# A change to a kernel

A Trainium2 kernel in Tile for eight cores. Each change is traced through the code before it is run; then its result is given, and at the end why.

## The reference

~~~python
import numpy as np
import jax
import jax.numpy as jnp
def _softmax(x, axis=-1):
    return jax.nn.softmax(x, axis=axis)
def _gelu(x):
    return jax.nn.gelu(x, approximate=True)
def _silu(x):
    return jax.nn.silu(x)
def _sigmoid(x):
    return jax.nn.sigmoid(x)
def _layernorm(x, axis=-1, eps=1e-05):
    m = jnp.mean(x, axis=axis, keepdims=True)
    v = jnp.var(x, axis=axis, keepdims=True)
    return (x - m) / jnp.sqrt(v + eps)
def _scatter_add(tgt, idx, src, axis=0):
    return tgt.at[idx].add(src)
def _segment_sum(src, seg, n):
    return jax.ops.segment_sum(src, seg, n)
kernel_name = 'mk_vit_tower_cls_d1_tok_img1024_r4_6f9102'
def setup_float32(seed: int=0):
    np.random.seed(seed)
    _w = jnp.asarray
    def _rec_inputs():
        import jax
        import jax.numpy as jnp
        _rk = jax.random.key(0)
        x = jax.random.uniform(jax.random.fold_in(_rk, 1), (16, 3, 256, 256), jnp.float32, 0.0, 1)
        cls_tok = 0.02 * jax.random.normal(jax.random.fold_in(_rk, 5), (1, 1, 256), jnp.float32)
        return (x, cls_tok)
    x, cls_tok = _rec_inputs()
    def _L0_tok_setup():
        import jax, jax.numpy as jnp
        import numpy as np
        _GRAY_W = (0.2989, 0.587, 0.114)
        key = jax.random.key(0)
        x = jax.random.uniform(key, (32, 3, 256, 256), dtype=jnp.float32)
        sx = jnp.array([[-3.0, 0.0, 3.0], [-10.0, 0.0, 10.0], [-3.0, 0.0, 3.0]], dtype=jnp.float32)
        scharr = jnp.stack([sx, sx.T])[:, None, :, :]
        return {'x': x, 'scharr': scharr}
    _L0_tok_all = _L0_tok_setup()
    _L0_tok_in = {k: v for k, v in _L0_tok_all.items() if k in ('scharr',)}
    del _L0_tok_all
    def _L0_attn_setup():
        import jax, jax.numpy as jnp
        import numpy as np
        KEY_DIM = 256
        SCALE = KEY_DIM ** (-0.5)
        key = jax.random.key(0)
        k1, k2, k3, k4 = jax.random.split(key, 4)
        B, S, E = (4, 512, 256)
        x = jax.random.normal(k1, (B, S, E), dtype=jnp.float32)
        WQ = jax.random.normal(k2, (KEY_DIM, E), dtype=jnp.float32) * E ** (-0.5)
        WK = jax.random.normal(k3, (KEY_DIM, E), dtype=jnp.float32) * E ** (-0.5)
        WV = jax.random.normal(k4, (KEY_DIM, E), dtype=jnp.float32) * E ** (-0.5)
        return {'x': x, 'WQ': WQ, 'WK': WK, 'WV': WV}
    _L0_attn_all = _L0_attn_setup()
    _L0_attn_in = {k: v for k, v in _L0_attn_all.items() if k in ('WQ', 'WK', 'WV')}
    del _L0_attn_all
    def _L0_ffn_setup():
        import jax, jax.numpy as jnp
        import numpy as np
        B, SEQ, DIM = (2, 1024, 256)
        E, S = (8, 128)
        HID = 4 * DIM
        SCALE = DIM ** 0.5
        def rmsnorm(x, gamma):
            n = jnp.linalg.norm(x, axis=-1, keepdims=True)
            return x / jnp.maximum(n, 1e-12) * SCALE * gamma
        key = jax.random.key(0)
        ks = jax.random.split(key, 4)
        w_init = lambda k, shape: jax.random.normal(k, shape, dtype=jnp.float32) * 0.02
        return {'x': jax.random.normal(ks[0], (B, SEQ, DIM), dtype=jnp.float32), 'norm_gamma': jnp.ones((DIM,), jnp.float32), 'slot_norm_gamma': jnp.ones((DIM,), jnp.float32), 'slot_embeds': jax.random.normal(ks[1], (E, S, DIM), dtype=jnp.float32), 'w1': w_init(ks[2], (E, DIM, HID)), 'b1': jnp.zeros((E, HID), jnp.float32), 'w2': w_init(ks[3], (E, HID, DIM)), 'b2': jnp.zeros((E, DIM), jnp.float32)}
    _L0_ffn_all = _L0_ffn_setup()
    _L0_ffn_in = {k: v for k, v in _L0_ffn_all.items() if k in ('norm_gamma', 'slot_norm_gamma', 'slot_embeds', 'w1', 'b1', 'w2', 'b2')}
    del _L0_ffn_all
    return {'x': x, 'cls_tok': cls_tok, 'L0_tok_scharr': _L0_tok_in['scharr'], 'L0_attn_WQ': _L0_attn_in['WQ'], 'L0_attn_WK': _L0_attn_in['WK'], 'L0_attn_WV': _L0_attn_in['WV'], 'L0_ffn_norm_gamma': _L0_ffn_in['norm_gamma'], 'L0_ffn_slot_norm_gamma': _L0_ffn_in['slot_norm_gamma'], 'L0_ffn_slot_embeds': _L0_ffn_in['slot_embeds'], 'L0_ffn_w1': _L0_ffn_in['w1'], 'L0_ffn_b1': _L0_ffn_in['b1'], 'L0_ffn_w2': _L0_ffn_in['w2'], 'L0_ffn_b2': _L0_ffn_in['b2']}
def reference_float32(x, cls_tok, L0_tok_scharr, L0_attn_WQ, L0_attn_WK, L0_attn_WV, L0_ffn_norm_gamma, L0_ffn_slot_norm_gamma, L0_ffn_slot_embeds, L0_ffn_w1, L0_ffn_b1, L0_ffn_w2, L0_ffn_b2):
    import jax
    import jax.numpy as jnp
    def _L0_tok_ref(x, scharr):
        import jax, jax.numpy as jnp
        import numpy as np
        _GRAY_W = (0.2989, 0.587, 0.114)
        w = jnp.asarray(_GRAY_W, dtype=x.dtype)
        gray = jnp.einsum('bchw,c->bhw', x, w)[:, None]
        edges = jax.lax.conv_general_dilated(gray, scharr, window_strides=(1, 1), padding='SAME', dimension_numbers=('NCHW', 'OIHW', 'NCHW'))
        abs_edges = jnp.sqrt(jnp.square(edges))
        edge = abs_edges.sum(axis=1) / 2
        return edge
    def _L0_attn_ref(x, WQ, WK, WV):
        import jax, jax.numpy as jnp
        import numpy as np
        KEY_DIM = 256
        SCALE = KEY_DIM ** (-0.5)
        q = jnp.einsum('bse,ke->bsk', x, WQ)
        k = jnp.einsum('bse,ke->bsk', x, WK)
        v = jnp.einsum('bse,ve->bsv', x, WV)
        scores = jnp.einsum('bsk,btk->bst', q, k) * SCALE
        masked = jnp.where(jnp.tril(scores) == 0, -jnp.inf, scores)
        attn = jax.nn.softmax(masked, axis=-1)
        return jnp.einsum('bst,btv->bsv', attn, v)
    def _L0_ffn_ref(x, norm_gamma, slot_norm_gamma, slot_embeds, w1, b1, w2, b2):
        import jax, jax.numpy as jnp
        import numpy as np
        B, SEQ, DIM = (2, 1024, 256)
        E, S = (8, 128)
        HID = 4 * DIM
        SCALE = DIM ** 0.5
        def rmsnorm(x, gamma):
            n = jnp.linalg.norm(x, axis=-1, keepdims=True)
            return x / jnp.maximum(n, 1e-12) * SCALE * gamma
        xn = rmsnorm(x, norm_gamma)
        sn = rmsnorm(slot_embeds, slot_norm_gamma)
        logits = jnp.einsum('bnd,esd->bnes', xn, sn)
        dispatch = jax.nn.softmax(logits, axis=1)
        b, n, e, s = logits.shape
        combine = jax.nn.softmax(logits.reshape(b, n, e * s), axis=-1)
        slots = jnp.einsum('bnd,bnes->besd', xn, dispatch)
        h = jnp.einsum('besd,edh->besh', slots, w1) + b1[None, :, None, :]
        h = jax.nn.gelu(h, approximate=False)
        eo = jnp.einsum('besh,ehd->besd', h, w2) + b2[None, :, None, :]
        eo = eo.reshape(b, e * s, DIM)
        out = jnp.einsum('bmd,bnm->bnd', eo, combine)
        return out
    h = _L0_tok_ref(x, L0_tok_scharr)
    h = jnp.concatenate([jnp.broadcast_to(cls_tok, (h.shape[0], 1, h.shape[2])), h], axis=1)
    h = h + _L0_attn_ref(_layernorm(h, axis=-1), L0_attn_WQ, L0_attn_WK, L0_attn_WV)
    h = h + _L0_ffn_ref(_layernorm(h, axis=-1), L0_ffn_norm_gamma, L0_ffn_slot_norm_gamma, L0_ffn_slot_embeds, L0_ffn_w1, L0_ffn_b1, L0_ffn_w2, L0_ffn_b2)
    return h
_drawn_inputs = setup_float32
def setup_float32(seed=0):
    import zlib
    import numpy as np
    out = dict(_drawn_inputs(seed))
    spreads = {'L0_ffn_norm_gamma': (1.0, 0.2),
     'L0_ffn_slot_norm_gamma': (1.0, 0.2),
     'L0_ffn_b1': (0.0, 0.658),
     'L0_ffn_b2': (0.0, 0.1)}
    factors = {}
    for name, (base, spread) in spreads.items():
        noise = np.random.default_rng([zlib.crc32(name.encode()), seed]).standard_normal(out[name].shape)
        drawn = base * np.exp(spread * noise) if base else spread * noise
        out[name] = jnp.asarray(drawn.astype(out[name].dtype))
    for name, factor in factors.items():
        out[name] = (out[name] * factor).astype(out[name].dtype)
    return out
def setup_inputs():
    return {k: jnp.asarray(v).astype(jnp.bfloat16) for k, v in setup_float32(0).items()}
def reference(**inputs):
    out = reference_float32(**{k: v.astype(jnp.float32) for k, v in inputs.items()})
    return jax.tree.map(lambda v: v.astype(jnp.bfloat16), out)
~~~

## The kernel

This version passes the check below. Parts that the changes do not touch are left out, as marked.

~~~python
import ml_dtypes
import numpy as np
from concourse import mybir
from concourse.libnrt import PhysicalAddress, get_dma_mask_from_physical, logical_to_physical_core_id
F32 = mybir.dt.float32
BF = mybir.dt.bfloat16
AF = mybir.ActivationFunctionType
OP = mybir.AluOpType
AX = mybir.AxisListType
BIG = 1e30
GS = 1.4308033765436718
def input_shard_spec():
# ... lines 13 to 30 left out
        o.fn, o.cost, o.func, o.bonus = fn, cost, func, bonus
# ... lines 32 to 112 left out
def kernel(tc, ins, outs):
    nc = tc.nc
    V, S, G, T = nc.vector, nc.scalar, nc.gpsimd, nc.tensor
# ... lines 116 to 121 left out
    with tc.sbuf_pool(name="big", bufs=1) as big, tc.psum_pool(name="ps", bufs=1) as psp:
        plan = Plan()
        names = iter(range(100000))
        def sb(shape, dt, name=None):
            return Buf(big, shape, dt, name or f"t{next(names)}")
        def rot(shape, dt, tag, slots):
            return Buf(big, shape, dt, f"{tag}_{next(names)}", tag, slots)
        def pa(shape, dt=F32):
            return Buf(psp, shape, dt, f"pa_{next(names)}", "a", 8)
        def E_(e):
            return {"V": V, "S": S, "G": G}[e]
        def mm(n, cols):
            return {"P": n * max(0.0235, cols * 0.000512) + 0.01}
        def act(cols, extra=0.0):
            return 0.09 + cols * 0.00083 + extra
        def copy(dst, dkey, dap, src, sap, cv, cs, bonus=0.0, w=None):
            def fn(e):
                if e == "V":
                    V.tensor_copy(out=dap(), in_=sap())
                else:
                    S.copy(out=dap(), in_=sap())
            c = {}
            if cv:
                c["V"] = cv
            if cs:
                c["S"] = cs
            plan(c, fn, r=[src], w=w or [(dst, dkey) if dkey is not None else dst], bonus=bonus)
        pos = [1.3]
        def load(buf, fn, kb, key=None):
            def go(e):
# ... lines 152 to 158 stand in the diff
        WQs, WKs, WVs = (rot([128, 2, 256], BF, "n1", 9) for n in ("WQs", "WKs", "WVs"))
        SE, rows, B2B = rot([128, 8, 256], BF, "xw2_", 1), sb([68, 128], BF, "rows"), sb([128, 2048], BF, "B2B")
        W1 = [rot([128, 2, 1024], BF, f"W1_{e}_", 1) for e in range(8)]
# ... lines 162 to 183 stand in the diff
            dma(out=rows[64:66, :], in_=ng_.rearrange("(a p) -> a p", p=128))
            dma(out=rows[66:68, :], in_=sg_.rearrange("(a p) -> a p", p=128))
        load(rows, load_rows, 60)
        for e in range(8):
            load(W1[e], lambda e=e: dma(out=W1[e][:], in_=w1[e].rearrange("(c p) h -> p c h", p=128)), 524)
            load(W2[e], lambda e=e: dma(out=W2[e][:], in_=w2[e].rearrange("(c p) d -> p c d", p=128)), 524)
        load(B2B, lambda: dma(out=B2B[:], in_=b2.rearrange("e d -> (e d)").partition_broadcast(128)), 524)
        ones, half, onef = sb([128, 128], BF, "ones"), sb([128, 8], F32, "half"), sb([128, 1], F32, "onef")
        gray = [sb([128, 2, 258], BF, f"gray{b}") for b in range(2)]
        plan({"V": 0.15}, lambda e: V.memset(ones[:], 1.0), w=[ones], bonus=900)
        plan({"G": 0.2}, lambda e: G.memset(I130[:], 0.0), w=[I130], bonus=900)
        plan({"G": 0.35}, lambda e: G.affine_select(out=I130[:], in_=I130[:], compare_op=OP.not_equal, fill=1.0, base=1,
                                                   pattern=[[-1, 130]], channel_multiplier=1), w=[I130], bonus=900)
        for c in range(3):
            plan({"V": 0.13, "G": 0.3}, lambda e, c=c: E_(e).tensor_scalar(out=wd[:, c, :], in0=I130[:, 1:129], scalar1=gw[c], scalar2=1.0,
                                                                            op0=OP.mult, op1=OP.mult), r=[I130], w=[(wd, c)], bonus=600)
        plan({"V": 0.06}, lambda e: V.memset(half[:], -0.5), w=[half], bonus=800)
        for b in range(2):
            plan({"V": 0.06}, lambda e, b=b: V.memset(gray[b][:, :, 0:1], 0.0), w=[(gray[b], "l")], bonus=700)
            plan({"V": 0.06}, lambda e, b=b: V.memset(gray[b][:, :, 257:258], 0.0), w=[(gray[b], "r")], bonus=700)
        plan({"V": 0.06}, lambda e: V.memset(onef[:], 1.0), w=[onef], bonus=700)
        warm = sb([1, 2], F32, "warm")
        plan({"S": 1.5}, lambda e: S.activation(out=warm[:], in_=half[0:1, 0:2], func=AF.Exp), r=[half], w=[warm], bonus=700)
        pwarm = pa([128, 4, 128])
        NW = 5
        for k in range(NW):
# ... lines 210 to 216 stand in the diff
            r0 = sb([n, k], F32)
            for q, src in enumerate(srcs):
                st = sb([n, 6], F32)
                plan({"V": 0.335}, lambda e, st=st, src=src: V.bn_stats(out=st[:], in_=src[0:n, :]), r=[src], w=[st], bonus=bonus)
                plan({"V": 0.075}, lambda e, st=st, q=q: V.bn_aggr(out=mv[:, q, :], in_=st[:]), r=[st], w=[(mv, q)], bonus=bonus)
            def guard(e):
                if rms:
# ... lines 224 to 230 stand in the diff
                                                               op0=OP.mult, op1=OP.mult), r=[mv, r], w=[nmr], bonus=bonus)
            for q, (src, dst) in enumerate(zip(srcs, dsts)):
                def normalize(e, q=q, src=src, dst=dst):
                    o, i_ = dst[0:n, :], src[0:n, :]
                    if e == "S":
                        S.activation(out=o, in_=i_, func=AF.Identity, scale=r[:, q:q + 1], bias=nmr[:, q:q + 1])
                    else:
                        E_(e).tensor_scalar(out=o, in0=i_, scalar1=r[:, q:q + 1], scalar2=nmr[:, q:q + 1], op0=OP.mult, op1=OP.add)
# ... lines 239 to 245 stand in the diff
            def go(e):
                for dc in range(2):
                    T.matmul(p[:, dc:dc + 1], src[:, dc * 128:(dc + 1) * 128], one(), start=True, stop=True)
            plan(mm(2, 1), go, r=[src, ones, onef], w=[p])
# ... lines 250 to 270 stand in the diff
                def go(e, c=c, ks=ks):
                    for k in ks:
                        T.matmul(pg[:], wd[:, k, :], X[b][:, c], start=k == 0, stop=k == 2)
                plan(mm(len(ks), 512), go, r=[(wd, c), (X[b], c)], w=[pg], bonus=3 - b)
            def gcopy(e):
                o, src = gray[b][:, :, 1:257], pg[:].rearrange("p (i w) -> p i w", i=2)
                if e == "V":
                    V.tensor_scalar(out=o, in0=src, scalar1=1.0 / GS, scalar2=None, op0=OP.mult)
                else:
# ... lines 280 to 306 stand in the diff
                        out=raw[:], in_=pe[:].rearrange("p f w -> p w f"), axis=AX.X, op=OP.add, apply_absolute_value=True),
                        r=[pe], w=[raw], bonus=2)
                else:
                    ab = rot([128, 2, 256], F32, "ab", 2)
                    plan({"S": 0.478}, lambda e, pe=pe, ab=ab: S.activation(out=ab[:], in_=pe[:], func=AF.Abs), r=[pe], w=[ab])
                    plan({"V": 0.331, "G": 0.623}, lambda e, raw=raw, ab=ab: E_(e).tensor_tensor(
                        out=raw[:], in0=ab[:, 0], in1=ab[:, 1], op=OP.add), r=[ab], w=[raw])
                edge[b, i], hn[b, i] = raw, sb([128, 256], BF)
            ln([edge[b, i] for i in range(2)], [hn[b, i] for i in range(2)], 128, False, bonus=2 - 2 * b)
        pA, A = pa([128, 2, 256]), sb([128, 2, 256], BF, "A")
        def proj(e):
            for ec in range(2):
                for kc in range(2):
                    T.matmul(pA[:, ec, :], WQs[:, kc, ec * 128:(ec + 1) * 128], WKs[:, kc, :], start=kc == 0, stop=kc == 1)
        plan(mm(4, 256), proj, r=[WQs, WKs], w=[pA])
        plan({"S": 0.52}, lambda e: S.activation(out=A[:], in_=pA[:], func=AF.Copy, scale=-1.0 / 16.0), r=[pA], w=[A])
        pwv, WVT = pa([128, 2, 256], BF), sb([128, 2, 256], BF, "WVT")
        def wvt(e):
            for vc in range(2):
                for ec in range(2):
                    T.transpose(pwv[:, ec, vc * 128:(vc + 1) * 128], WVs[:, vc, ec * 128:(ec + 1) * 128], ident[:])
        plan(mm(4, 128), wvt, r=[WVs, ident], w=[pwv])
        copy(WVT, None, lambda: WVT[:], pwv, lambda: pwv[:], 0.331, 0.478)
        clsf, hnc = sb([1, 256], F32, "clsf"), pad([128, 256], BF, "hnc")
        plan({"G": 0.336}, lambda e: G.tensor_copy(out=clsf[:], in_=clsr[:]), r=[clsr], w=[clsf])
# ... lines 332 to 334 left out
        Vc, h1c, yc = pad([128, 256], BF, "Vc"), pad([128, 256], F32, "h1c"), pad([128, 256], BF, "yc")
# ... lines 336 to 339 left out
        plan(mm(2, 256), vcls, r=[xTc, WVT], w=[pvc])
        copy(Vc, None, lambda: Vc[0:1, :], pvc, lambda: pvc[0:1, :], 0.331, 0.31)
        plan({"V": 0.335}, lambda e: V.tensor_add(out=h1c[0:1, :], in0=clsf[:], in1=pvc[0:1, :]), r=[clsf, pvc], w=[h1c])
# ... lines 343 to 347 left out
        plan({"V": 0.07}, lambda e: V.tensor_copy(out=yTf[:], in_=yTc[:]), r=[yTc], w=[yTf])
# ... lines 349 to 353 left out
        plan({"V": 0.135}, lambda e: V.tensor_copy(out=par[:], in_=prow[:, 0:68]), r=[prow], w=[par])
        plan({"V": 0.07}, lambda e: V.tensor_mul(out=gg[:], in0=par[:, 64:66], in1=par[:, 66:68]), r=[par], w=[gg])
        plan({"V": 0.07}, lambda e: V.tensor_mul(out=ycg[:], in0=yTf[:], in1=par[:, 64:66]), r=[par, yTf], w=[ycg])
        ssq, rs = sb([128, 8], F32, "ssq"), sb([128, 8], F32, "rs")
        SEn, snT = rot([128, 8, 256], BF, "xw3_", 1), sb([128, 2, 1024], BF, "snT")
        for j in range(8):
            junk = rot([128, 256], BF, "junk", 2)
            plan({"S": 0.405}, lambda e, j=j, junk=junk: S.activation(out=junk[:], in_=SE[:, j, :], func=AF.Square,
                                                                       accum_out=ssq[:, j:j + 1]), r=[SE], w=[junk, (ssq, j)])
        plan({"V": 0.07}, lambda e: V.tensor_scalar(out=ssq[:], in0=ssq[:], scalar1=1e-24, scalar2=1.0 / 256.0,
                                                    op0=OP.max, op1=OP.mult), w=[ssq])
        for j in range(0, 8, 4):
            plan({"G": 1.0}, lambda e, j=j: G.tensor_tensor(out=rs[:, j:j + 4], in0=ssq[:, j:j + 4], in1=half[:, 0:4], op=OP.pow),
                 r=[ssq, half], w=[(rs, j // 4)])
        for j in range(8):
            def scale(e, j=j):
# ... lines 370 to 388 left out
        def attention(b):
            bo = 1.5 - 1.5 * b
            pt, xT = pa([128, 2, 2, 128], BF), rot([128, 2, 257], BF, "n1", 9)
            for i in range(2):
                def tr(e, i=i):
                    for ec in range(2):
                        T.transpose(pt[:, ec, i, :], hn[b, i][:, ec * 128:(ec + 1) * 128], ident[:])
                plan(mm(2, 128), tr, r=[hn[b, i], ident], w=[pt], bonus=bo)
            copy(xT, "m", lambda: xT[:, :, 1:257].rearrange("p a (i n) -> p a i n", i=2), pt, lambda: pt[:], 0.331, 0.478, bo)
            plan({"G": 0.125}, lambda e: G.tensor_copy(out=xT[:, :, 0], in_=xTc[:]), r=[xTc], w=[(xT, "c")])
            ptt, tT = pa([128, 2, 256]), rot([128, 2, 256], BF, "n1", 9)
            def tmm(e):
                for e2 in range(2):
                    for ec in range(2):
                        T.matmul(ptt[:, e2, :], A[:, ec, e2 * 128:(e2 + 1) * 128], xT[:, ec, 1:257], start=ec == 0, stop=ec == 1)
            plan(mm(4, 256), tmm, r=[A, (xT, "m")], w=[ptt], bonus=bo)
            copy(tT, None, lambda: tT[:], ptt, lambda: ptt[:], 0.598, 0.478, bo)
            pv, Vv = pa([128, 2, 256]), rot([128, 2, 256], BF, "n1", 9)
            def vmm(e):
                for k in range(2):
                    for ec in range(2):
                        T.matmul(pv[:, k, :], xT[:, ec, 1 + k * 128:129 + k * 128], WVT[:, ec, :], start=ec == 0, stop=ec == 1)
            plan(mm(4, 256), vmm, r=[WVT, (xT, "m")], w=[pv], bonus=bo)
            copy(Vv, None, lambda: Vv[:], pv, lambda: pv[:], 0.598, 0.478, bo)
# ... lines 413 to 447 stand in the diff
                h1[b, i], y[b, i] = h, sb([128, 256], BF)
            ln([h1[b, i] for i in range(2)], [y[b, i] for i in range(2)], 128, True, bonus=bo)
            for i in range(2):
                def ytr(e, i=i):
                    for dc in range(2):
                        T.transpose(pyt[:, dc, i, :], y[b, i][:, dc * 128:(dc + 1) * 128], ident[:])
                plan(mm(2, 128), ytr, r=[y[b, i], ident], w=[pyt], bonus=bo)
            copy(yT[b], None, lambda: yT[b][:].rearrange("p a (i n) -> p a i n", i=2), pyt, lambda: pyt[:], 0.331, 0.478, bo)
        attention(0)
        attention(1)
        plc, lTc, nlTc = pa([128, 8]), sb([128, 8], F32, "lTc"), sb([128, 8], F32, "nlTc")
        def clog(e):
            for j in range(8):
                for dc in range(2):
                    T.matmul(plc[:, j:j + 1], snT[:, dc, j * 128:(j + 1) * 128], yTc[:, dc:dc + 1], start=dc == 0, stop=dc == 1)
        plan(mm(16, 1), clog, r=[snT, yTc], w=[plc])
        plan({"V": 0.07}, lambda e: V.tensor_copy(out=lTc[:], in_=plc[:]), r=[plc], w=[lTc])
        plan({"V": 0.07}, lambda e: V.tensor_scalar(out=nlTc[:], in0=lTc[:], scalar1=-1.0, scalar2=None, op0=OP.mult), r=[lTc], w=[nlTc])
        cm, pcm, ncb = sb([128, 1], BF), pa([128, 128]), sb([128, 1], F32)
        plan({"V": 0.07}, lambda e: V.reduce_max(out=cm[:], in_=lTc[:], axis=AX.X), r=[lTc], w=[cm])
        plan(mm(1, 128), lambda e: T.matmul(pcm[:], cm[:, 0:1].to_broadcast([128, 128]), ident[:], start=True, stop=True),
             r=[cm, ident], w=[pcm])
        plan({"V": 0.2}, lambda e: V.reduce_max(out=ncb[:], in_=pcm[:], axis=AX.X, negate=True), r=[pcm], w=[ncb])
# ... lines 471 to 474 left out
        plan({"V": 0.07}, lambda e: V.tensor_copy(out=Ecsb[:], in_=Ecs[:]), r=[Ecs], w=[Ecsb])
        plan(mm(1, 1), lambda e: T.matmul(pes[:], ones[:], Ecsb[:], start=True, stop=True), r=[ones, Ecsb], w=[pes])
        plan({"V": 0.07}, lambda e: V.reciprocal(out=rEc[:], in_=pes[:]), r=[pes], w=[rEc])
        plan({"V": 0.07}, lambda e: V.tensor_scalar(out=Ecn[:], in0=Ec[:], scalar1=rEc[:, 0:1], scalar2=None, op0=OP.mult),
             r=[Ec, rEc], w=[Ecn])
# ... lines 480 to 482 left out
        def dispatch(b):
# ... lines 484 to 487 left out
                plan({"G": 0.623, "V": 0.202}, lambda e, i=i: E_(e).tensor_tensor(out=yp[i][:], in0=y[b, i][:], in1=Ycb[:], op=OP.subtract),
                     r=[y[b, i], Ycb], w=[yp[i]], bonus=bo)
            pls, tree = [], []
            DT, ng, sd, dtc = rot([128, 8, 256], BF, "k4", 7), sb([128, 8], F32), sb([128, 8], F32), sb([128, 8], F32)
            for hf in range(2):
                J = slice(hf * 4, hf * 4 + 4)
                for q2 in range(2):
                    pl = pa([128, 2, 256])
                    pls.append(pl)
                    j0 = hf * 4 + q2 * 2
                    J2 = slice(j0, j0 + 2)
                    def lmm(e, pl=pl, j0=j0):
                        for q in range(2):
                            for dc in range(2):
                                T.matmul(pl[:, q, :], snT[:, dc, (j0 + q) * 128:(j0 + q + 1) * 128], yT[b][:, dc, :],
                                         start=q == 0 and dc == 0, stop=dc == 1, skip_group_check=True)
                    plan(mm(4, 256), lmm, r=[snT, yT[b], nlTc] + ([dg[b - 1]] if b else []), w=[pl], bonus=bo)
                    plan({"V": 0.6}, lambda e, pl=pl, J2=J2: V.reduce_max(out=ng[:, J2], in_=pl[:], axis=AX.X),
                         r=[pl], w=[(ng, j0)], bonus=bo)
                    plan({"V": 0.07}, lambda e, J2=J2: V.scalar_tensor_tensor(
                        out=ng[:, J2], in0=ng[:, J2], scalar=-1.0, in1=nlTc[:, J2], op0=OP.mult, op1=OP.min),
                        r=[nlTc], w=[(ng, j0)], bonus=bo)
                    tm = rot([128, 512], BF, "tm", 3)
                    if not tree:
                        copy(tm, None, lambda tm=tm: tm[:], pl, lambda pl=pl: pl[:].rearrange("p q t -> p (q t)"), 0.598, 0.478, bo)
                    else:
                        plan({"V": 0.598}, lambda e, pl=pl, tm=tm, prev=tree[-1]: V.tensor_tensor(
                            out=tm[:], in0=pl[:].rearrange("p q t -> p (q t)"), in1=prev[:], op=OP.max), r=[pl, tree[-1]], w=[tm], bonus=bo)
                    tree.append(tm)
                    for q in range(2):
                        plan({"S": 0.451}, lambda e, pl=pl, q=q, j=j0 + q: S.activation(
# ... lines 519 to 527 stand in the diff
                    def norm(e, j=j):
                        if e == "S":
                            S.activation(out=DT[:, j, :], in_=DT[:, j, :], func=AF.Copy, scale=sd[:, j:j + 1])
                        else:
                            E_(e).tensor_scalar(out=DT[:, j, :], in0=DT[:, j, :], scalar1=sd[:, j:j + 1], scalar2=1.0,
# ... lines 533 to 539 stand in the diff
                    T.transpose(ptm[:, i, :], tm2[:, i * 128:(i + 1) * 128], ident[:])
            plan(mm(2, 128), tmt, r=[tm2, ident], w=[ptm], bonus=bo)
            plan({"V": 0.34}, lambda e: V.reduce_max(out=nmx[:], in_=ptm[:], axis=AX.X, negate=True), r=[ptm], w=[nmx], bonus=bo)
            for i in range(2):
                plan({"V": 0.13, "G": 0.34}, lambda e, i=i: E_(e).tensor_scalar(
                    out=dg[b][:, i * 128:(i + 1) * 128], in0=ident[:], scalar1=nmx[:, i:i + 1], scalar2=1.0, op0=OP.mult, op1=OP.mult),
                    r=[nmx, ident], w=[(dg[b], i)], bonus=bo)
            for k, pl in enumerate(pls):
                plan(mm(1, 512), lambda e, pl=pl: T.matmul(pl[:], ones[:], dg[b][:].unsqueeze(1).to_broadcast([128, 2, 256]),
                                                           start=False, stop=True, skip_group_check=True),
                     r=[ones, dg[b]], w=[pl], bonus=bo)
                plan({"S": 0.478}, lambda e, pl=pl, k=k: S.activation(out=ET[b][:, 2 * k:2 * k + 2, :], in_=pl[:], func=AF.Exp),
                     r=[pl], w=[(ET[b], k)], func="exp", bonus=bo)
            D = {}
            for hf in range(2):
                for i in range(2):
                    p = pa([128, 512], BF)
                    def dtr(e, p=p, i=i, hf=hf):
                        for q in range(4):
                            T.transpose(p[:, q * 128:(q + 1) * 128], DT[:, hf * 4 + q, i * 128:(i + 1) * 128], ident[:])
                    plan(mm(4, 128), dtr, r=[(DT, hf * 4 + q) for q in range(4)] + [ident], w=[p], bonus=bo)
                    D[hf, i] = rot([128, 512], BF, "n1", 9)
                    copy(D[hf, i], None, lambda d=D[hf, i]: d[:], p, lambda p=p: p[:], 0.331, 0.478, bo)
                for dc in range(2):
# ... lines 564 to 568 left out
                    def sle(e, psl=psl, hf=hf, dc=dc):
# ... lines 570 to 573 left out
                        else:
                            S.activation(out=o, in_=psl[:], func=AF.Identity, scale=par[:, 64 + dc:65 + dc], bias=ycg[:, dc:dc + 1])
                    plan({"V": 0.719, "S": 0.664}, sle, r=[psl, yTf, par, ycg], w=[(slj, (b, dc, hf))], bonus=bo)
# ... lines 577 to 579 left out
        plan({"G": 0.1}, lambda e: G.memset(eo[:, :, :, 256:258], 1.0), w=[(eo, "ones")])
        def expert(x_, bs, bonus=0.0):
            n = 128 * len(bs)
            hT = rot([128, 8, 256], BF, "k4", 7)
            per = 2 if len(bs) == 2 else 4
            for g in range(8 // per):
                ph = pa([128, per, n])
                def upm(e, g=g, ph=ph):
                    for q in range(per):
                        hc = g * per + q
                        for dc in range(2):
                            T.matmul(ph[:, q, :], W1[x_][:, dc, hc * 128:(hc + 1) * 128],
                                     slj[:, dc, bs[0]:bs[-1] + 1, x_ * 128:(x_ + 1) * 128], start=dc == 0, stop=dc == 1)
                plan(mm(2 * per, n), upm, r=[W1[x_], (hT, "claim")] + [(slj, (b, dc, x_ // 4)) for b in bs for dc in range(2)],
                     w=[ph], bonus=bonus)
                if len(bs) == 1:
                    hb = rot([128, 4, 128], F32, "hb", 2)
                    k0 = x_ * 8 + g * 4
# ... lines 598 to 604 stand in the diff
                    hc = g * per + q
                    plan({"S": 0.358}, lambda e, ph=ph, q=q, hc=hc: S.activation(
                        out=hT[:, hc, 0:n], in_=ph[:, q, :], func=AF.Gelu, bias=par[:, x_ * 8 + hc:x_ * 8 + hc + 1]),
                        r=[ph, par], w=[(hT, hc)], func="gelu", bonus=bonus)
            for k, b in enumerate(bs):
                pe = pa([128, 256])
                def dnm(e, k=k, pe=pe):
                    for hc in range(8):
                        T.matmul(pe[:], hT[:, hc, k * 128:(k + 1) * 128], W2[x_][:, hc, :], start=hc == 0, stop=hc == 7)
                plan(mm(8, 256), dnm, r=[W2[x_], hT], w=[pe], bonus=bonus)
                plan({"V": 0.335}, lambda e, b=b, pe=pe: V.tensor_add(out=eo[:, x_, b, 0:256], in0=pe[:], in1=B2B[:, x_ * 256:(x_ + 1) * 256]),
                     r=[pe, B2B], w=[(eo, (x_, b))], bonus=bonus)
        mine = {(b, i): sb([128, 256 + 2 * i], BF, f"mine{b}{i}") for b in range(2) for i in range(2)}
        link = sb([1, 1], F32, "link")
        def combine(b):
            po = [pa([128, 257]) for _ in range(2)]
            pc = pa([128, 2])
            def part(i, lo, hi):
                def go(e):
                    for x_ in range(lo, hi):
                        T.matmul(po[i][:, 0:256 + (lo == 0)], ET[b][:, x_, i * 128:(i + 1) * 128], eo[:, x_, b, 0:256 + (lo == 0)],
                                 start=x_ == 0, stop=x_ == 7, skip_group_check=True)
# ... lines 627 to 643 left out
                plan({"V": 0.396}, lambda e, i=i, rc=rc: V.scalar_tensor_tensor(
                    out=mine[b, i][:, 0:256], in0=po[i][:, 0:256], scalar=rc[:, 0:1], in1=h1[b, i][:], op0=OP.mult, op1=OP.add),
                    r=[(po[i], "o"), rc, h1[b, i]], w=[(mine[b, i], "m")], bonus=200)
            plan(mm(14, 1), cls_part(0, 7), r=[Ecn] + [(eo, (x_, b)) for x_ in range(7)], w=[pc], bonus=190)
            plan(mm(2, 1), cls_part(7, 8), r=[Ecn, (eo, (7, b))], w=[pc], bonus=190)
            plan({"V": 0.07}, lambda e: V.tensor_add(out=mine[b, 1][:, 256:258], in0=pc[:], in1=h1cT[:]), r=[pc, h1cT],
                 w=[(mine[b, 1], "c")], bonus=190)
# ... lines 651 to 664 left out
        bis = [(0, 0), (0, 1), (1, 0), (1, 1)]
        ov = out.rearrange("(r b) t d -> b t r d", b=2)
        with tc.collective(replica_groups=[list(range(8))], shared_outs=[every[k][:] for k in bis], sems=4) as cc:
            for arm in tc.SwitchCoreId([mybir.EngineType.Pool, mybir.EngineType.SP, mybir.EngineType.PE, mybir.EngineType.DVE,
                                        mybir.EngineType.Activation]):
                rank = arm.logical % 8
                chip = [logical_to_physical_core_id(arm.logical - rank + r, arm.node_id_4, trn_type="TRN2") for r in range(8)]
                if rank:
                    mask = get_dma_mask_from_physical(chip[rank], chip[0])
                    root = PhysicalAddress.from_phys(chip[0], node_id=arm.node_id_4)
                    for n, k in enumerate(bis):
                        cc.remote_dma(every[k][:, rank, :], mine[k][:], remote_sem=cc.sems[n], pid=root.pnc,
                                      routing_id=root.rid, dma_engine_mask=mask)
                    continue
                cc.wait_entry_barrier(synchronizes=[])
# ... lines 680 to 686 stand in the diff
                    V.tensor_copy(out=every[b, 1][:, 0, 256:258], in_=mine[b, 1][:, 256:258])
                for b, i in bis:
                    nc.sync.dma_start(out=rows_of[b, i][:, 1:8], in_=every[b, i][:, 1:8, 0:256])
                    if i == 1:
                        pc = psp.tile([8, 2, 128], BF, tag="a0", name=f"pcls{b}_{int(arm)}")
                        for dc in range(2):
                            T.transpose(pc[:, dc, :], every[b, 1][:, :, 256 + dc], ident[:])
                        oc = big.tile([8, 256], BF, name=f"oc{b}_{int(arm)}", tag=f"oc{b}")
                        V.tensor_copy(out=oc[:], in_=pc[:].rearrange("r c p -> r (c p)"))
                        nc.scalar.dma_start(out=ov[b][0], in_=oc[:])
~~~

## The check

Each version is built for the chip and then run in the instruction-level simulator with its race detector on. The run must end, and the outputs must be finite and agree with the reference within bounds. A version can fail by a data race, a semaphore race, a deadlock, NaN or inf, wrong values, a read of memory that it has not written, or a refusal by the build. The simulator fills memory that was never written with NaN and refuses most reads of bytes that still belong to an earlier tile. Tile gives a tile its slot at its first write; tiles of one tag take their slots in the order in which the code first writes them, while other ready work may be reordered; a deadlock over slots is found when the kernel is built. The race detector takes semaphore waits and drains, with what follows from them, as order. Queue order serves between TensorE's matmuls and transposes, except in the row-tile case below; on another engine it does not order a compute instruction's write after an earlier compute instruction's read, whatever the distance. It also counts as data races, when nothing orders them, two engines on one PSUM bank and 32-partition quadrant, reads included; two matmuls from different row tiles of one tiling mode into one bank and quadrant; and two Pool instructions in which different Q7 cores both read or both write the same 16 partitions, the cores being counted from each operand's start partition. A wait on an engine's compute instruction covers its earlier compute instructions. Most reads of SBUF or PSUM bytes last written under another tensor's name are refused, padding included.

## Change 1, to the kernel above

~~~diff
--- before.py
+++ after.py
@@ -152,7 +152,7 @@
                 fn()
             plan({"D": kb / 330.0 + 0.03}, go, w=[(buf, key) if key is not None else buf], bonus=10000 - len(plan.ops))
         scb, I130, clsr = sb([128, 18], BF, "scb"), sb([128, 130], BF, "I130"), sb([1, 256], BF, "clsr")
-        maskt, wd = sb([128, 514], BF, "maskt"), sb([128, 3, 128], BF, "wd")
+        maskt, wd = sb([128, 128], BF, "maskt"), sb([128, 3, 128], BF, "wd")
         bf = ml_dtypes.bfloat16
         gw = [float(bf(w * GS)) for w in (0.2989, 0.587, 0.114)]
         X = [rot([128, 3, 2, 256], BF, f"xw{b}_", 1) for b in range(2)]
@@ -162,22 +162,33 @@
         W2 = [rot([128, 8, 256], BF, f"W2_{e}_", 1) for e in range(8)]
         W1[6].tag, W2[6].tag, W1[7].tag, W2[7].tag = "xw0_", "xw1_", "xw2_", "tb"
         row, tok = np.arange(128)[:, None], np.arange(128)[None, :]
-        mk = np.zeros((128, 2, 257))
-        for i in range(2):
-            mk[:, i, 1:129] = np.where(tok > row, BIG, 0.0)
-            mk[:, i, 129:257] = np.where(tok > row + i - 1, BIG, 0.0)
-        mask_table = nc.inline_tensor(mk.reshape(128, 514).astype(ml_dtypes.bfloat16))
+        mask_table = nc.inline_tensor(np.where(tok > row, BIG, 0.0).astype(bf))
+        sel = np.zeros((128, 3), np.float32)
+        for k in range(9):
+            sel[k, k // 3] = sel[32 + k, k // 3] = (0.2989, 0.587, 0.114)[k % 3]
+        sel_table = nc.inline_tensor(sel)
+        gsel, XH = sb([128, 3], F32, "gsel"), sb([128, 2, 2, 256], BF, "XH")
         dma = nc.sync.dma_start
         plan({"D": 1.15}, lambda e: None, bonus=20000)
         load(scb, lambda: dma(out=scb[:], in_=scharr.rearrange("f o a b -> (f o a b)").partition_broadcast(128)), 5)
         for b in range(2):
             for c in range(3):
-                load(X[b], lambda b=b, c=c: dma(out=X[b][:, c], in_=x[b, c].rearrange("(p i) w -> p i w", i=2)), 131, c)
+                load(X[b], lambda b=b, c=c: dma(out=X[b][:, c], in_=x[b, c].rearrange("(i p) w -> p i w", i=2)), 131, c)
+        load(gsel, lambda: dma(out=gsel[:], in_=sel_table[:]), 10)
+        def load_halo(dx):
+            n = 255 if dx != 1 else 256
+            for k in (0, 32):
+                for b in range(2):
+                    dma(out=XH[k + dx * 3:k + dx * 3 + 3, b, :, dx == 0:(dx == 0) + n],
+                        in_=x[b, :, 127:129, dx == 2:(dx == 2) + n])
+        plan({"G": 0.8}, lambda e: G.memset(XH[:], 0.0), w=[XH], bonus=11000)
+        for dx in range(3):
+            load(XH, lambda dx=dx: load_halo(dx), 60, dx)
         load(clsr, lambda: dma(out=clsr[:], in_=cls_tok[0]), 5)
         load(WVs, lambda: dma(out=WVs[:], in_=WV.rearrange("(c p) e -> p c e", p=128)), 131)
         load(WQs, lambda: dma(out=WQs[:], in_=WQ.rearrange("(c p) e -> p c e", p=128)), 131)
         load(WKs, lambda: dma(out=WKs[:], in_=WK.rearrange("(c p) e -> p c e", p=128)), 131)
-        load(maskt, lambda: dma(out=maskt[:], in_=mask_table[:]), 131)
+        load(maskt, lambda: dma(out=maskt[:], in_=mask_table[:]), 60)
         load(SE, lambda: dma(out=SE[:], in_=se.rearrange("e s d -> s e d")), 524)
         def load_rows():
             dma(out=rows[0:64, :], in_=b1.rearrange("e (h p) -> (e h) p", p=128))
@@ -210,7 +221,7 @@
             def warmup(e):
                 for n in range(8):
                     T.matmul(pwarm[:, n % 4, :], ones[:], ones[:], start=True, stop=True)
-            plan({"P": 0.85}, warmup, r=[ones], w=[pwarm], bonus=500)
+            plan({"P": 0.52}, warmup, r=[ones], w=[pwarm], bonus=500)
         def ln(srcs, dsts, n, rms, eps=1e-5, bonus=0.0):
             k = len(srcs)
             mv, r, nmr = sb([n, k, 2], F32), sb([n, k], F32), sb([n, k], F32)
@@ -224,7 +235,7 @@
                     E_(e).tensor_scalar(out=r0[:], in0=mv[:, :, 1], scalar1=1e-5 * 1e-24 / 256.0, scalar2=None, op0=OP.max)
                 else:
                     E_(e).tensor_scalar(out=r0[:], in0=mv[:, :, 1], scalar1=eps, scalar2=None, op0=OP.add)
-            plan({"V": 0.07, "G": 0.14}, guard, r=[mv], w=[r0], bonus=bonus)
+            plan({"V": 0.07, "G": 0.175}, guard, r=[mv], w=[r0], bonus=bonus)
             plan({"G": 0.35 + 0.16 * k}, lambda e: G.tensor_tensor(out=r[:], in0=r0[:], in1=half[0:n, 0:k], op=OP.pow),
                  r=[r0, half], w=[r], bonus=bonus)
             plan({"V": 0.07}, lambda e: V.scalar_tensor_tensor(out=nmr[:], in0=mv[:, :, 0], scalar=-1.0, in1=r[:],
@@ -239,7 +250,7 @@
                 plan({"V": 0.323, "S": 0.493, "G": 0.527}, normalize, r=[src, nmr, r], w=[dst], bonus=bonus)
         def pad(shape, dt, name):
             t = sb(shape, dt, name)
-            plan({"G": 0.35}, lambda e: G.memset(t[:], 0.0), w=[t])
+            plan({"G": 0.24}, lambda e: G.memset(t[:], 0.0), w=[t])
             return t
         def col(dst, src, one):
             p = pa([128, 2])
@@ -250,21 +261,33 @@
             plan({"V": 0.07}, lambda e: V.tensor_copy(out=dst[:], in_=p[:]), r=[p], w=[dst])
         sc = sb([128, 18], F32, "sc")
         plan({"V": 0.08}, lambda e: V.tensor_scalar(out=sc[:], in0=scb[:], scalar1=0.5, scalar2=None, op0=OP.mult), r=[scb], w=[sc])
-        TB = rot([128, 3, 6, 130], BF, "tb", 1)
-        B2t, B3t, ident = sb([128, 6, 128], BF, "B2t"), sb([128, 6, 128], BF, "B3t"), sb([128, 128], BF, "ident")
-        for dy in (1, 2, 0):
-            for f in range(2):
-                for dx in range(3):
-                    def tb(e, dy=dy, f=f, dx=dx):
-                        q, k = f * 3 + dx, f * 9 + dy * 3 + dx
-                        if e == "S":
-                            S.activation(out=TB[:, dy, q, :], in_=I130[:], func=AF.Copy, scale=sc[:, k:k + 1])
-                        else:
-                            E_(e).tensor_scalar(out=TB[:, dy, q, :], in0=I130[:], scalar1=sc[:, k:k + 1], scalar2=1.0,
-                                                op0=OP.mult, op1=OP.mult)
-                    plan({"V": 0.165, "S": 0.295, "G": 0.34}, tb, r=[I130, sc], w=[(TB, (dy, f * 3 + dx))])
-        tbk = [[(TB, (dy, q)) for q in range(6)] for dy in range(3)]
+        TB, ident = rot([128, 6, 128], BF, "tb", 1), sb([128, 128], BF, "ident")
+        for q in range(6):
+            for n, dy in enumerate((1, 2, 0)):
+                def tb(e, q=q, n=n, dy=dy):
+                    k = (q // 3) * 9 + dy * 3 + q % 3
+                    if n:
+                        V.scalar_tensor_tensor(out=TB[:, q, :], in0=I130[:, dy:dy + 128], scalar=sc[:, k:k + 1], in1=TB[:, q, :],
+                                               op0=OP.mult, op1=OP.add)
+                    elif e == "S":
+                        S.activation(out=TB[:, q, :], in_=I130[:, dy:dy + 128], func=AF.Copy, scale=sc[:, k:k + 1])
+                    else:
+                        E_(e).tensor_scalar(out=TB[:, q, :], in0=I130[:, dy:dy + 128], scalar1=sc[:, k:k + 1], scalar2=1.0,
+                                            op0=OP.mult, op1=OP.mult)
+                plan({"V": 0.2} if n else {"V": 0.165, "S": 0.295, "G": 0.34}, tb, r=[I130, sc], w=[(TB, q)])
         plan({"G": 0.23}, lambda e: G.tensor_copy(out=ident[:], in_=I130[:, 1:129]), r=[I130], w=[ident])
+        HW, hp, h4, hb4, hd4 = (sb([128, 2, 2, 128], BF, "HW"), sb([128, 2, 2, 3], F32, "hp"), sb([128, 2, 2], F32, "h4"),
+                                sb([128, 2, 2], BF, "hb4"), sb([128, 2, 2], F32, "hd4"))
+        plan({"G": 0.5}, lambda e: G.memset(HW[:], 0.0), w=[HW])
+        plan({"V": 0.09, "G": 0.18}, lambda e: E_(e).tensor_tensor(
+            out=hp[:], in0=sc[:].rearrange("p (f a d) -> p f a d", f=2, a=3)[:, :, 0:3:2, :],
+            in1=gsel[:].unsqueeze(1).unsqueeze(1).to_broadcast([128, 2, 2, 3]), op=OP.mult), r=[sc, gsel], w=[hp])
+        plan({"V": 0.09}, lambda e: V.reduce_sum(out=h4[:], in_=hp[:], axis=AX.X), r=[hp], w=[h4])
+        plan({"V": 0.07, "G": 0.15}, lambda e: E_(e).tensor_copy(out=hb4[:], in_=h4[:]), r=[h4], w=[hb4])
+        plan({"V": 0.07, "G": 0.18}, lambda e: E_(e).tensor_tensor(out=hd4[:], in0=h4[:], in1=hb4[:], op=OP.subtract), r=[h4, hb4], w=[hd4])
+        for a, m in ((0, 0), (1, 127)):
+            plan({"V": 0.07, "G": 0.15}, lambda e, a=a, m=m: E_(e).tensor_copy(out=HW[0:32, :, a, m], in_=hb4[0:32, :, a]), r=[hb4], w=[HW])
+            plan({"V": 0.07, "G": 0.15}, lambda e, a=a, m=m: E_(e).tensor_copy(out=HW[32:64, :, a, m], in_=hd4[32:64, :, a]), r=[hd4], w=[HW])
         def gray_of(b):
             pg = pa([128, 512])
             for c, ks in ((0, (0,)), (1, (1,)), (2, (2,))):
@@ -280,27 +303,17 @@
                     S.activation(out=o, in_=src, func=AF.Copy, scale=1.0 / GS)
             plan({"V": 0.598, "S": 0.478}, gcopy, r=[pg], w=[(gray[b], "m")], bonus=3 - b)
         gray_of(0)
-        plan({"V": 0.47}, lambda e: V.tensor_add(out=B2t[:], in0=TB[:, 2, :, 1:129], in1=TB[:, 0, :, 0:128]),
-             r=tbk[2] + tbk[0], w=[B2t])
-        plan({"V": 0.47}, lambda e: V.tensor_add(out=B3t[:], in0=TB[:, 0, :, 1:129], in1=TB[:, 2, :, 2:130]),
-             r=tbk[2] + tbk[0], w=[B3t])
         gray_of(1)
-        def band(i, k, q):
-            if i == k:
-                return TB[:, 1, q, 1:129]
-            return B2t[:, q, :] if i == 0 else B3t[:, q, :]
         edge, hn = {}, {}
         for b in range(2):
             for i in range(2):
                 pe = pa([128, 2, 256])
-                for f, ks in ((0, (i,)), (0, (1 - i,)), (1, (i,)), (1, (1 - i,))):
-                    def conv(e, b=b, i=i, f=f, ks=ks, pe=pe):
-                        for k in ks:
-                            for dx in range(3):
-                                T.matmul(pe[:, f, :], band(i, k, f * 3 + dx), gray[b][:, k, dx:dx + 256],
-                                         start=k == i and dx == 0, stop=k != i and dx == 2)
-                    plan(mm(3 * len(ks), 256), conv, r=[gray[b]] + (tbk[1] if ks[0] == i else []) + ([(B2t, B3t)[i]] if 1 - i in ks else []),
-                         w=[pe], bonus=2 - 2 * b)
+                for f in range(2):
+                    def conv(e, b=b, i=i, f=f, pe=pe):
+                        for dx in range(3):
+                            T.matmul(pe[:, f, :], TB[:, f * 3 + dx, :], gray[b][:, i, dx:dx + 256], start=dx == 0, stop=False)
+                        T.matmul(pe[:, f, :], HW[:, f, 1 - i, :], XH[:, b, 1 - i, :], start=False, stop=True)
+                    plan(mm(4, 256), conv, r=[gray[b], XH, HW] + [(TB, f * 3 + dx) for dx in range(3)], w=[pe], bonus=2 - 2 * b)
                 raw = sb([128, 256], F32)
                 if b == 0:
                     plan({"V": 0.598}, lambda e, raw=raw, pe=pe: V.tensor_reduce(
@@ -413,35 +426,36 @@
             yT[b] = sb([128, 2, 256], BF)
             pyt = pa([128, 2, 2, 128], BF)
             for i in range(2):
-                psc = pa([128, 257])
-                def smm(e, i=i, psc=psc):
+                psc, W = pa([128, 257]), 129 + i * 128
+                def smm(e, i=i, psc=psc, W=W):
                     for ec in range(2):
-                        T.matmul(psc[:], tT[:, ec, i * 128:(i + 1) * 128], xT[:, ec, :], start=ec == 0, stop=False)
-                    T.matmul(psc[:], ident[:], maskt[:, i * 257:(i + 1) * 257], start=False, stop=True)
-                plan(mm(3, 257), smm, r=[tT, xT, maskt, ident], w=[psc], bonus=bo)
+                        T.matmul(psc[:, 0:W], tT[:, ec, i * 128:(i + 1) * 128], xT[:, ec, 0:W], start=ec == 0, stop=ec == 1,
+                                 skip_group_check=True)
+                    T.matmul(psc[:, W - 128:W], ident[:], maskt[:], start=False, stop=True, skip_group_check=True)
+                plan(mm(2, W + 64), smm, r=[tT, xT, maskt, ident], w=[psc], bonus=bo)
                 zm, ms = rot([128, 257], F32, "f1", 6), rot([128, 257], F32, "f1", 6)
                 nm, P, sp, rp = sb([128, 1], F32), sb([128, 257], BF), sb([128, 1], F32), sb([128, 1], F32)
-                plan({"V": 0.332}, lambda e, zm=zm, psc=psc: V.tensor_scalar(
-                    out=zm[:], in0=psc[:], scalar1=0.0, scalar2=BIG, op0=OP.is_equal, op1=OP.mult), r=[psc], w=[zm], bonus=bo)
-                plan({"V": 0.345}, lambda e, zm=zm, psc=psc, ms=ms, nm=nm: V.tensor_tensor_reduce(
-                    out=ms[:], in0=psc[:], in1=zm[:], scale=1.0, scalar=3e38, op0=OP.add, op1=OP.min, accum_out=nm[:]),
+                plan({"V": 0.2 + 0.132 * i}, lambda e, zm=zm, psc=psc, W=W: V.tensor_scalar(
+                    out=zm[:, 0:W], in0=psc[:, 0:W], scalar1=0.0, scalar2=BIG, op0=OP.is_equal, op1=OP.mult), r=[psc], w=[zm], bonus=bo)
+                plan({"V": 0.212 + 0.133 * i}, lambda e, zm=zm, psc=psc, ms=ms, nm=nm, W=W: V.tensor_tensor_reduce(
+                    out=ms[:, 0:W], in0=psc[:, 0:W], in1=zm[:, 0:W], scale=1.0, scalar=3e38, op0=OP.add, op1=OP.min, accum_out=nm[:]),
                     r=[psc, zm], w=[ms, nm], bonus=bo)
-                plan({"S": 0.5}, lambda e, P=P, ms=ms, nm=nm, sp=sp: S.activation(
-                    out=P[:], in_=ms[:], func=AF.Exp, bias=nm[:, 0:1], scale=-1.0, accum_out=sp[:]),
+                plan({"S": 0.393 + 0.107 * i}, lambda e, P=P, ms=ms, nm=nm, sp=sp, W=W: S.activation(
+                    out=P[:, 0:W], in_=ms[:, 0:W], func=AF.Exp, bias=nm[:, 0:1], scale=-1.0, accum_out=sp[:]),
                     r=[ms, nm], w=[P, sp], func="exp", bonus=bo)
                 plan({"V": 0.075}, lambda e, rp=rp, sp=sp: V.reciprocal(out=rp[:], in_=sp[:]), r=[sp], w=[rp], bonus=bo)
-                pp, PT = pa([128, 3, 128], BF), sb([128, 3, 128], BF)
-                def ptr(e, P=P, pp=pp):
-                    for k, lo in enumerate((1, 129, 0)):
+                pp, PT = pa([128, 2 + i, 128], BF), sb([128, 2 + i, 128], BF)
+                def ptr(e, P=P, pp=pp, i=i):
+                    for k, lo in enumerate((1, 129, 0) if i else (1, 0)):
                         T.transpose(pp[:, k, :], P[:, lo:lo + 128], ident[:])
-                plan(mm(3, 128), ptr, r=[P, ident], w=[pp], bonus=bo)
-                copy(PT, None, lambda PT=PT: PT[:], pp, lambda pp=pp: pp[:], 0.267, 0.37, bo)
+                plan(mm(2 + i, 128), ptr, r=[P, ident], w=[pp], bonus=bo)
+                copy(PT, None, lambda PT=PT: PT[:], pp, lambda pp=pp: pp[:], 0.2 + 0.067 * i, 0.264 + 0.106 * i, bo)
                 po, h = pa([128, 256]), sb([128, 256], F32)
-                def avm(e, po=po, PT=PT):
-                    for k in range(2):
+                def avm(e, po=po, PT=PT, i=i):
+                    for k in range(i + 1):
                         T.matmul(po[:], PT[:, k, :], Vv[:, k, :], start=k == 0, stop=False)
-                    T.matmul(po[:], PT[:, 2, :], Vc[:], start=False, stop=True)
-                plan(mm(3, 256), avm, r=[PT, Vv, Vc], w=[po], bonus=bo)
+                    T.matmul(po[:], PT[:, i + 1, :], Vc[:], start=False, stop=True)
+                plan(mm(2 + i, 256), avm, r=[PT, Vv, Vc], w=[po], bonus=bo)
                 plan({"V": 0.396}, lambda e, h=h, po=po, rp=rp, i=i: V.scalar_tensor_tensor(
                     out=h[:], in0=po[:], scalar=rp[:, 0:1], in1=edge[b, i][:], op0=OP.mult, op1=OP.add),
                     r=[po, rp, edge[b, i]], w=[h], bonus=bo)
@@ -519,9 +533,9 @@
                             out=DT[:, j, :], in_=pl[:, q, :], func=AF.Exp, bias=ng[:, j:j + 1], accum_out=sd[:, j:j + 1]),
                             r=[pl, (ng, j0)], w=[(DT, j0 + q), (sd, j0 + q)], func="exp", bonus=bo)
                 ngk, sdk = [(ng, hf * 4), (ng, hf * 4 + 2)], [(sd, hf * 4 + q) for q in range(4)]
-                plan({"V": 0.07, "G": 0.14}, lambda e, J=J: E_(e).tensor_add(out=dtc[:, J], in0=lTc[:, J], in1=ng[:, J]), r=ngk + [lTc], w=[(dtc, hf)], bonus=bo)
+                plan({"V": 0.07, "G": 0.175}, lambda e, J=J: E_(e).tensor_add(out=dtc[:, J], in0=lTc[:, J], in1=ng[:, J]), r=ngk + [lTc], w=[(dtc, hf)], bonus=bo)
                 plan({"S": 0.097}, lambda e, J=J: S.activation(out=dtc[:, J], in_=dtc[:, J], func=AF.Exp), w=[(dtc, hf)], func="exp", bonus=bo)
-                plan({"V": 0.07, "G": 0.14}, lambda e, J=J: E_(e).tensor_add(out=sd[:, J], in0=sd[:, J], in1=dtc[:, J]), r=[(dtc, hf)], w=sdk, bonus=bo)
+                plan({"V": 0.07, "G": 0.175}, lambda e, J=J: E_(e).tensor_add(out=sd[:, J], in0=sd[:, J], in1=dtc[:, J]), r=[(dtc, hf)], w=sdk, bonus=bo)
                 plan({"V": 0.07}, lambda e, J=J: V.reciprocal(out=sd[:, J], in_=sd[:, J]), w=sdk, bonus=bo)
                 for q in range(4):
                     j = hf * 4 + q
@@ -533,7 +547,7 @@
                                                 op0=OP.mult, op1=OP.mult)
                     plan({"G": 0.445, "V": 0.196, "S": 0.4}, norm, r=[(sd, j)], w=[(DT, j)], bonus=bo)
             tm2, ptm, nmx = sb([128, 256], BF), pa([128, 2, 128], BF), sb([128, 2], F32)
-            plan({"V": 0.202, "G": 0.623}, lambda e: E_(e).tensor_tensor(out=tm2[:], in0=tree[-1][:, 0:256], in1=tree[-1][:, 256:512], op=OP.max),
+            plan({"V": 0.202}, lambda e: V.tensor_tensor(out=tm2[:], in0=tree[-1][:, 0:256], in1=tree[-1][:, 256:512], op=OP.max),
                  r=[tree[-1]], w=[tm2], bonus=bo)
             def tmt(e):
                 for i in range(2):
@@ -598,7 +612,7 @@
                     plan({"V": 0.602}, lambda e, ph=ph, hb=hb, k0=k0: V.tensor_tensor(
                         out=hb[:], in0=ph[:], in1=par[:, k0:k0 + 4].unsqueeze(2).to_broadcast([128, 4, 128]), op=OP.add),
                         r=[ph, par], w=[hb], bonus=bonus)
-                    plan({"S": 0.520}, lambda e, hb=hb, g=g: S.activation(
+                    plan({"S": 0.457}, lambda e, hb=hb, g=g: S.activation(
                         out=hT[:, g * 4:g * 4 + 4, 0:128], in_=hb[:], func=AF.Gelu), r=[hb], w=[(hT, g)], func="gelu", bonus=bonus)
                     continue
                 for q in range(per):
@@ -680,7 +694,7 @@
                 total = sum(bin(get_dma_mask_from_physical(c, chip[0])).count("1") for c in chip[1:])
                 for n, (b, i) in enumerate(bis):
                     cc.wait_inc(cc.sems[n], total, acquire=[every[b, i][:]])
-                rows_of = {(b, i): ov[b][1:257].rearrange("(p i) r d -> i p r d", i=2)[i] for b, i in bis}
+                rows_of = {(b, i): ov[b][1:257].rearrange("(i p) r d -> i p r d", i=2)[i] for b, i in bis}
                 for b, i in bis:
                     nc.scalar.dma_start(out=rows_of[b, i][:, 0], in_=mine[b, i][:, 0:256])
                 for b in range(2):
~~~

### Trace

1. The hunks in order.
- `maskt` shrinks to [128,128].
- X loads go from `(p i)` to `(i p)`. New names: `sel`, `gsel` [128,3] fp32 and `XH` [128,2,2,256] bf16, with a Pool memset and 12 halo DMAs.
- Warmup, guard and pad change only in cost.
- `TB` becomes [128,6,128] on tag `tb`. `B2t`, `B3t` and `tbk` go. `HW`, `hp`, `h4`, `hb4` and `hd4` arrive.
- conv issues three band matmuls plus one halo matmul per f.
- Attention uses width `W` on `psc`, `zm`, `ms`, `P`, and 2+i blocks in `pp` and `PT`.
- Two dispatch adds change cost. `tm2` becomes V only, and the Gelu cost changes.
- `rows_of` follows `(i p)`.

2. X and row order. `x[b, c].rearrange("(i p) w -> p i w", i=2)` puts row i*128+p on partition p. Hence gray[b][:,0] holds rows 0..127 and gray[b][:,1] rows 128..255. Does any printed line still assume interleaving? xT is filled with `p a (i n)`, giving token i*128+n at column 1+token. Vv block k takes columns 1+k*128. Output uses `ov[b][1:257].rearrange("(i p) r d -> i p r d", i=2)[i]`. All agree, while dispatch sums over tokens regardless of order.

3. Bands. `affine_select` fills 1 where 1+p-j=0, so I130[p,p+1]=1. `I130[:, dy:dy+128]` is then 1 at p=m+dy-1, the input row of tap dy for output m. For q=0, dy=1, k=3; dy=2, k=6; dy=0, k=0. For q=5, k=9+3+2=14, then 17, then 11. The three diagonals do not overlap, so in-place bf16 accumulation is a placement and loses nothing beyond the tap's own rounding. The first write covers all 128 columns of the slice before `scalar_tensor_tensor` reads it. The fp32 scalar column and both SBUF tensors start at partition 0, so no different-quadrant pair arises on VectorE.

4. Tag `tb`. The slot's other tenant, `W2[7]`, needs 8*256*2=4096 bytes; TB now needs 1536. The old TB needed 4680, so the slot becomes 4096. First writes remain TB, then W2[7]; TB's last readers are the convs, which depend on no W2 load.

5. Halo contents. Partition k+dx*3+c holds channel c, rows 127 and 128. For dx=0, n=255: XH columns 1..255 take x 0..254. For dx=1 all 256 columns. For dx=2, columns 0..254 take x 1..255. Missing border columns stay zero from `G.memset(XH[:], 0.0)`. A destination slice [3,2,n] matches its source [3,2,n]. Could the memset land after a DMA? It has bonus 11000, needs nothing, and precedes the loads in the code; D starts with a 1.15 item and earlier X loads. Tile then orders the overlapping accesses. The left-out Plan lines decide the exact emission.

6. Halo weights. sel[dx*3+c, dx]=weight of c, repeated at 32. hp multiplies sc taps at dy 0 and 2 by gsel, giving [128,2,2,3]: three free dimensions, as a tensor_tensor's 3-D pattern allows. The sum over d leaves 0.5*tap(f,dy,dx)*w(c). Rows 9..31 and 41..127 are zero. hb4 is the bf16 part on 0..31 and hd4 the remainder on 32..63, against duplicated x: a two-term split. HW is zeroed, then a=0 goes to column 0, a=1 to column 127. For i=0, `HW[:, f, 1, :]` with XH row 128 and dy=2 feeds output row 127. For i=1, a=0, XH row 127, dy=0 feeds output row 128. Correct, and the scale matches gray, which has GS divided out.

7. HW write order. May a Pool copy at partition 32 race the memset? Counted from the start partition, cores 0 and 1 would write 32..63, which cores 2 and 3 cleared. The overlap on HW is an explicit write-write pair that Tile's access history records, and hd4's producer is a recorded read-after-write. Whether Pool is chosen (`"V": 0.07, "G": 0.15`) depends on left-out lines. A neighbouring Pool instruction on other bytes, reading those partitions through cores 2 and 3 without a wait, could also meet the detector's Pool clause. No printed wait orders such a neighbour; this remains a doubt.

8. conv accumulation. pe is [128,2,256] fp32, one 2 KiB bank. f=0: start at dx=0, two adds, halo add with stop. f=1's start clears the bank's bits but not its data, as the Trainium skill's PSUM page states. f=0 is already complete, both plan items write pe in order, and TensorE writes land in issue order. The halo matmul reads all 128 partitions of HW and XH, both fully memset, so no NaN enters.

9. Attention i=0: W=129. Scores fill psc columns 0..128; the mask adds at 1..128, where ec=0 set the bits, so it accumulates despite the earlier stop (`last_mm` has no effect, per the same page). Column 1+tok is masked when tok>row: the causal rule. i=1: W=257, mask at 129..256, tokens 0..127 visible. Correct. Dropped columns 129..256 for i=0 are all in the future, with weight zero.

10. Partial widths. zm, ms and P are written 0:W and read 0:W. Transposes for i=0 use lo=1 (1..128) and lo=0 (0..127), inside 129 columns. For i=1, lo=129 ends at 256. pp and PT have 2+i blocks, all written. avm i=0: PT[:,0] with Vv[:,0], then PT[:,1] with Vc. i=1: two, then PT[:,2]. Vc is zero outside row 0, so only the class column counts there. Closed.

11. Masked arithmetic. psc holds the negated score plus 1e30; zm adds 1e30 at exact zeros; the min ignores both. exp(-1e30+nm) is 0. The class column remains available, so no row is empty.

12. Space and the rest. Removed B2t/B3t (3072 B), 516 B of maskt and 584 B of tb outweigh XH, HW and the small tiles (about 3.2 KiB). `bf` is bound before its new use. Bool slice bounds act as 0 or 1. Restricting tm2 to V takes `"G": 0.623` out of its choices.

13. Weighing. Values, masks, halo and row order close on the printed lines. The riskiest new access is the HW write at partitions 32..63 over the Pool memset; its overlapping writes close through Tile's recorded dependency. The residual worry is a Pool neighbour under step 7. The forecast is a pass, with a Pool data race as the chief alternative.

Verdict before the run: it passes the check (chance of passing: 71 in 100).

### Result

The version passed the check.

## Why change 1 passed

A near version gave wrong values:

~~~text
AssertionError: relative error 9.862957e-02 > 2e-2
assert 0.09862957201426635 < 0.02
~~~

From that version to this one:

~~~diff
--- before.py
+++ after.py
@@ -182,4 +182,5 @@
                     dma(out=XH[k + dx * 3:k + dx * 3 + 3, b, :, dx == 0:(dx == 0) + n],
                         in_=x[b, :, 127:129, dx == 2:(dx == 2) + n])
+        plan({"G": 0.8}, lambda e: G.memset(XH[:], 0.0), w=[XH], bonus=11000)
         for dx in range(3):
             load(XH, lambda dx=dx: load_halo(dx), 60, dx)
@@ -205,5 +206,4 @@
         plan({"G": 0.35}, lambda e: G.affine_select(out=I130[:], in_=I130[:], compare_op=OP.not_equal, fill=1.0, base=1,
                                                    pattern=[[-1, 130]], channel_multiplier=1), w=[I130], bonus=900)
-        plan({"G": 0.8}, lambda e: G.memset(XH[:], 0.0), w=[XH], bonus=11000)
         for c in range(3):
             plan({"V": 0.13, "G": 0.3}, lambda e, c=c: E_(e).tensor_scalar(out=wd[:, c, :], in0=I130[:, 1:129], scalar1=gw[c], scalar2=1.0,
~~~

The place where this breaks most easily is the zero fill of `XH` against the twelve halo copies. Both write the same bytes: `load_halo` fills only partitions 0 to 8 and 32 to 40, and within them leaves a border column for dx 0 and 2. The halo matmul contracts all 128 partitions, so the fill is needed, and it must come first.

What keeps it right is that `plan({"G": 0.8}, lambda e: G.memset(XH[:], 0.0), w=[XH], bonus=11000)` now stands before `load(XH, lambda dx=dx: load_halo(dx), 60, dx)`. Two writes to the same bytes of one buffer are ordered here by the order in which the code records them; the bonus does not reverse it.

In the near version the memset was planned after the loads, beside the `I130` fill. Its bonus of 11000 was the same, yet the copies came first and the fill erased them. `XH` was then zero, the halo matmul added nothing, and output rows 127 and 128 of each edge image lost one neighbour row. That is finite and raises no race, since the two writes were ordered, only the wrong way round. It came out as `relative error 9.862957e-02 > 2e-2`. The deciding rule is borne out by the two runs, which differ only in where the memset is planned; the `Plan` lines that would show it are left out.

On a chip. No chip run of this version is shown, and a pass in the simulator leaves that open.

The trace in hindsight. The forecast was right. Step 5 decided it: it asked whether the memset could land after a DMA and answered that it "precedes the loads in the code". It also cited "bonus 11000", which does not decide: the near version had the same bonus and failed. It left the emission to left-out `Plan` lines; the two runs settle that code order holds.

Step 7 is right that cores 0 and 1 "would write 32..63, which cores 2 and 3 cleared", though on those partitions the copy writes only column `m` for each f. Its doubt about a Pool neighbour is settled for this schedule by the clean run.

Step 12 says "about 3.2 KiB": `XH` 2048, `HW` 1024 and `gsel`, `hp`, `h4`, `hb4`, `hd4` at 12, 48, 16, 8 and 16 make 3172 bytes, which is 3.1 KiB before padding. Its "516 B of maskt" is false: `maskt` went from 1028 to 256 bytes a partition, a saving of 772, so the conclusion on space stands.

To carry over. When a buffer is cleared and then partly filled by DMA, check that the clear is recorded before the fills in the code; a scheduling bonus does not put it first, and the reversed order gives zeros without any race.
